# A change to a kernel

A Trainium2 kernel in Tile for eight cores. Each change is traced through the code before it is run; then its result is given, and at the end why.

## The inputs

From the reference program:

~~~python
kernel_name = 'mk_seq_postln_d1_jaxref_r8_ed8a14'
~~~

The reference program's inputs, by name, type and shape, before any split over the cores:

~~~text
L0_attn_hidden_states: bfloat16 [2, 1024, 512]
L0_attn_Wq: bfloat16 [4096, 512]
L0_attn_Wk: bfloat16 [1024, 512]
L0_attn_Wv: bfloat16 [1024, 512]
L0_attn_Wo: bfloat16 [512, 4096]
L0_ffn_W_base: bfloat16 [512, 512]
L0_ffn_b_base: bfloat16 [512]
L0_ffn_W_router: bfloat16 [8, 512]
L0_ffn_b_router: bfloat16 [8]
L0_ffn_lora_A: bfloat16 [8, 512, 16]
L0_ffn_lora_B: bfloat16 [8, 16, 512]
~~~

## The kernel

This version passes the check below.

~~~python
import numpy as np
import ml_dtypes
import concourse.tile as tile
from concourse import mybir
from concourse.bass import MemoryType
from concourse.libnrt import ArmIdentity
from concourse.replica_groups import get_dma_mask_from_physical
BF = mybir.dt.bfloat16
F32 = mybir.dt.float32
FH = mybir.dt.float16
ACTF = mybir.ActivationFunctionType
ALU = mybir.AluOpType
AX = mybir.AxisListType
P = 128
S = 1024
E = 512
D = 128
NH = 8
NKV = 2
EPS = 1e-5
MASKED = -3e38
L_TINY, L_LOW, L_HIGH = 1e-36, 1e-30, 1e34
GROUPS = [list(range(8))]
def input_shard_spec():
    g = ("core_b", "hbm")
    return {
        "L0_attn_hidden_states": ("core_a", None, None),
        "L0_attn_Wq": (g, None),
        "L0_attn_Wk": (g, None),
        "L0_attn_Wv": (g, None),
        "L0_attn_Wo": (None, g),
    }
def _segments(t):
    q0 = 4 * t
    qs = range(q0, q0 + 4)
    up = [(q + 1, q) for q in qs if q + 1 <= 7]
    lo = [(q - 1, q) for q in qs if q - 1 >= 0]
    rest = {}
    for kb in range(8):
        rest[kb] = [q for q in qs if abs(q - kb) >= 2]
    full, small = (up, lo) if len(up) == 4 else (lo, up)
    by = {n: [k for k in range(8) if len(rest[k]) == n] for n in (1, 2, 3, 4)}
    one = list(by[1])
    k = one.pop()
    banks = [[(kk, q, 1) for kk, q in small] + [(k, rest[k][0], 1)],
             [(kk, rest[kk][0], 2) for kk in by[2]],
             [(kk, q, 1) for kk, q in full]]
    k3 = by[3][0]
    k1 = one.pop()
    banks.append([(k3, rest[k3][0], 3), (k1, rest[k1][0], 1)])
    for kk in by[4]:
        banks.append([(kk, rest[kk][0], 4)])
    where, out = {}, []
    for i, bank in enumerate(banks):
        c = 512 * i
        pieces = []
        for kk, q, n in bank:
            pieces.append((kk, q, n, c))
            for m in range(n):
                where[(kk, q + m)] = c + 128 * m
            c += 128 * n
        assert c == 512 * (i + 1)
        out.append(pieces)
    fullcols, smallcols = (1024, 512), (0, 384)
    masks = {"up": fullcols if full is up else smallcols, "lo": smallcols if full is up else fullcols}
    return out, where, masks
def _consts():
    f = 1.0 / 10000.0 ** (np.arange(0, D, 2, dtype=np.float32) / D)
    ang = np.arange(S, dtype=np.float32)[None, :] * f[:, None]
    cos = np.concatenate([np.cos(ang), np.cos(ang)], 0)
    sin = np.concatenate([np.sin(ang), -np.sin(ang)], 0)
    ident = np.eye(P, dtype=np.float32)
    sel = np.zeros((P, 4, P), np.float32)
    for r in range(8):
        for a in range(16):
            for j in range(4):
                sel[16 * r + a, j, 64 * (r // 4) + 4 * a + j] = 1.0
    small = np.concatenate([ident, 0.25 * ident, sel.reshape(P, 512)], 1)
    return small.astype(ml_dtypes.bfloat16), np.concatenate([cos, sin], 1).astype(np.float16)
def kernel(tc, ins, outs):
    nc = tc.nc
    out = outs[0]
    X, Wq, Wk, Wv, Wo = (ins["L0_attn_" + n] for n in ("hidden_states", "Wq", "Wk", "Wv", "Wo"))
    Wb, bb, Wr, br, LA, LB = (ins["L0_ffn_" + n] for n in ("W_base", "b_base", "W_router", "b_router", "lora_A", "lora_B"))
    small_np, trig_np = _consts()
    smallD = nc.inline_tensor(small_np, name="small_consts")
    trigD = nc.inline_tensor(trig_np, name="trig_consts")
    from contextlib import ExitStack
    with ExitStack() as st:
        cp = st.enter_context(tc.tile_pool(name="const", bufs=1))
        wp = st.enter_context(tc.tile_pool(name="work", bufs=2))
        pp = st.enter_context(tc.tile_pool(name="probs", bufs=2))
        rp = st.enter_context(tc.tile_pool(name="rope", bufs=3))
        dp = st.enter_context(tc.tile_pool(name="dram", bufs=2, space=MemoryType.DRAM))
        ps_s = st.enter_context(tc.psum_pool(name="ps_s", bufs=2))
        ps_o = st.enter_context(tc.psum_pool(name="ps_o", bufs=2))
        ps_m = st.enter_context(tc.psum_pool(name="ps_m", bufs=2))
        small = cp.tile([P, 768], BF, name="small")
        trig = cp.tile([P, 2, S], FH, name="trig")
        xn = cp.tile([P, 8, E], BF, name="xn")
        wk = cp.tile([P, 2, E], BF, name="wk")
        wv = cp.tile([P, 2, E], BF, name="wv")
        wq = cp.tile([P, 3, E], BF, name="wq")
        wr = cp.tile([8, E], BF, name="wr")
        xr = cp.tile([P, 8, E], BF, name="xr")
        rl = cp.tile([P, 4, 136], BF, name="rl")
        lb = cp.tile([P, E], BF, name="lb")
        bbt = cp.tile([P, E], BF, name="bbt")
        brt = cp.tile([P, 8], BF, name="brt")
        xv = X.rearrange("o (b p) e -> p (o b) e", p=P)
        dma = nc.sync.dma_start
        wqv = Wq.rearrange("(b p) e -> p b e", p=P)
        wkv = Wk.rearrange("(b p) e -> p b e", p=P)
        trv = trigD[:, :].rearrange("p (a s) -> p a s", a=2)
        zq = cp.tile([P, 5, 16, 32], BF, name="zq")
        zo = cp.tile([P, 8, 16, 32], BF, name="zo")
        zb = cp.tile([P, 4, 16, 32], BF, name="zb")
        dma(out=small[:, 0:128], in_=smallD[:, 0:128])
        dma(out=xn[:, 0:1, :], in_=xv[:, 0:1, :])
        dma(out=xn[:, 1:2, :], in_=xv[:, 1:2, :])
        dma(out=xn[:, 2:4, :], in_=xv[:, 2:4, :])
        dma(out=wk[:, 0:1, :], in_=wkv[:, 0:1, :])
        dma(out=wq[:, 0:1, :], in_=wqv[:, 0:1, :])
        dma(out=trig[:, :, 0:512], in_=trv[:, :, 0:512])
        dma(out=xn[:, 4:6, :], in_=xv[:, 4:6, :])
        dma(out=xn[:, 6:8, :], in_=xv[:, 6:8, :])
        dma(out=wv[:], in_=Wv.rearrange("(b p) e -> p b e", p=P))
        dma(out=trig[:, :, 512:1024], in_=trv[:, :, 512:1024])
        dma(out=wq[:, 1:3, :], in_=wqv[:, 1:3, :])
        dma(out=wk[:, 1:2, :], in_=wkv[:, 1:2, :])
        dma(out=small[:, 128:768], in_=smallD[:, 128:768])
        with nc.allow_non_contiguous_dma(reason="64-byte runs, off the critical path"):
            for h in range(3, 8):
                for j in range(4):
                    src = Wq[128 * h:128 * h + 128, :].rearrange("(i r) (n j c) -> j r n i c", r=32, j=4, c=32)[j]
                    dma(out=zq[32 * j:32 * j + 32, h - 3, :, :].rearrange("r (n i) c -> r n i c", n=4), in_=src)
            for j in range(4):
                src = Wo.rearrange("(i r) (n j c) -> j r n i c", r=32, j=4, c=32)[j]
                for n in range(8):
                    dma(out=zo[32 * j:32 * j + 32, n, :, :], in_=src[:, n])
            for j in range(4):
                src = Wb.rearrange("(i r) (n j c) -> j r n i c", r=32, j=4, c=32)[j]
                for n in range(4):
                    dma(out=zb[32 * j:32 * j + 32, n, :, :], in_=src[:, n])
        dma(out=wr[:], in_=Wr[:, :])
        dma(out=lb[:], in_=LB.rearrange("e r o -> (e r) o"))
        dma(out=bbt[:], in_=bb.rearrange("(o e) -> o e", o=1).to_broadcast([P, E]))
        dma(out=brt[:], in_=br.rearrange("(o e) -> o e", o=1).to_broadcast([P, 8]))
        with nc.allow_non_contiguous_dma(reason="lora A rows are 32 bytes"):
            for c in range(4):
                dma(out=rl[:, c, 8:136].rearrange("p (e r) -> p e r", e=8),
                    in_=LA[:, 128 * c:128 * (c + 1), :].rearrange("e p r -> p e r"))
        for t in range(2):
            dma(out=xr[:, 4 * t:4 * t + 4, :].rearrange("m j e -> m (j e)"), in_=X[0, 512 * t:512 * t + 512, :].rearrange("(m j) e -> m (j e)", j=4))
        ident, qident = small[:, 0:128], small[:, 128:256]
        esel = [small[:, 256 + 128 * j:384 + 128 * j] for j in range(4)]
        cos, sin = trig[:, 0, :], trig[:, 1, :]
        ones = cp.tile([P, P], BF, name="ones")
        nc.vector.memset(ones[:], 1.0)
        ones32 = cp.tile([P, P], F32, name="ones32")
        nc.vector.memset(ones32[:], 1.0)
        invk = cp.tile([P, 8], F32, name="invk")
        for k in range(8):
            nc.gpsimd.memset(invk[:, k:k + 1], 1.0 / (k + 1))
        eps = cp.tile([P, 1], F32, name="eps")
        nc.vector.memset(eps[:], EPS)
        avg = cp.tile([P, P], BF, name="avg")
        nc.gpsimd.memset(avg[:], 1.0 / E)
        nc.scalar.preload_act_table_set("natural_log_exp_and_others")
        zero8 = cp.tile([P, 8], F32, name="zero8")
        nc.gpsimd.memset(zero8[:], 0.0)
        xT = cp.tile([P, 4, S], BF, name="xT")
        wkT = cp.tile([P, 2, 4, 128], BF, name="wkT")
        wvT = cp.tile([P, 4, 256], BF, name="wvT")
        wqT = cp.tile([P, 8, 4, 128], BF, name="wqT")
        woT = cp.tile([P, 8, E], BF, name="woT")
        wbT = cp.tile([P, 4, E], BF, name="wbT")
        kT = cp.tile([P, 2, S], FH, name="kT")
        vx = cp.tile([P, 8, 2, 130], BF, name="vx")
        nc.gpsimd.memset(vx[:, :, :, 128:129], 1.0)
        def act_copy(dst, src):
            nc.scalar.copy(dst, src)
        def dve_copy(dst, src):
            nc.vector.tensor_copy(dst, src)
        def x_transpose(b, n, copy, pool, tag):
            pt = pool.tile([P, 4, n * 128], BF, tag=tag, name="ptx0")
            for i in range(n):
                for c in range(4):
                    nc.tensor.transpose(pt[:, c, 128 * i:128 * i + 128], xn[:, b + i, 128 * c:128 * c + 128], ident)
            copy(xT[:, :, 128 * b:128 * (b + n)], pt[:])
        def keep_warm(pool, tag, n):
            scratch = pool.tile([P, 128], F32, tag=tag, name="scratch")
            for _ in range(n):
                nc.tensor.matmul(scratch[:], lhsT=ones[:], rhs=ones[:], start=True, stop=True)
        def w_transpose(dst, src, copy, pool=None, tag="m"):
            pt = (pool or ps_m).tile([P, 4, 128], BF, tag=tag, name="ptw")
            for c in range(4):
                nc.tensor.transpose(pt[:, c, :], src[:, 128 * c:128 * c + 128], ident)
            copy(dst, pt[:])
        def wv_transpose():
            pt = ps_m.tile([P, 4, 256], BF, tag="m", name="ptv")
            for b in range(2):
                for c in range(4):
                    nc.tensor.transpose(pt[:, c, 128 * b:128 * b + 128], wv[:, b, 128 * c:128 * c + 128], ident)
            act_copy(wvT[:], pt[:])
        def block_transpose(dst, z):
            nc.vector.transpose(dst, z)
        def rope(dst, src_ps, t0, n, eng=None, late=False):
            raw = rp.tile([P, n], FH, tag="raw", name="raw")
            nc.scalar.copy(raw[:], src_ps)
            def rotate():
                m2 = rp.tile([P, n], FH, tag="m2", name="m2")
                nc.vector.tensor_mul(m2[0:64, :], raw[64:128, :], sin[64:128, t0:t0 + n])
                nc.vector.tensor_mul(m2[64:128, :], raw[0:64, :], sin[0:64, t0:t0 + n])
                m1 = rp.tile([P, n], FH, tag="m1", name="m1")
                (eng or nc.gpsimd).tensor_mul(m1[:], raw[:], cos[:, t0:t0 + n])
                nc.vector.tensor_add(dst, m1[:], m2[:])
            if late:
                return rotate
            rotate()
        def k_proj(kv, t, eng=None, late=False):
            kp = ps_m.tile([P, 512], F32, tag="m", name="kp")
            for c in range(4):
                nc.tensor.matmul(kp[:], lhsT=wkT[:, kv, c, :], rhs=xT[:, c, 512 * t:512 * t + 512], start=c == 0, stop=c == 3)
            return rope(kT[:, kv, 512 * t:512 * t + 512], kp[:], 512 * t, 512, eng, late)
        def v_proj(b, copy):
            vp = ps_o.tile([P, 2, 256], F32, tag="o", name="vp")
            for i in range(2):
                for c in range(4):
                    nc.tensor.matmul(vp[:, i, :], lhsT=xT[:, c, 128 * (b + i):128 * (b + i) + 128], rhs=wvT[:, c, :], start=c == 0, stop=c == 3)
            copy(vx[:, b:b + 2, :, 0:128], vp[:].rearrange("p b (k d) -> p b k d", k=2))
        units = [(t, h) for t in range(2) for h in range(NH)]
        NU = len(units)
        qTs, prs, ons, attnT = {}, {}, {}, {}
        for t in range(2):
            attnT[t] = wp.tile([P, NH, 512], BF, tag="attnT", name="attnT")
        def q_proj(u):
            t, h = units[u]
            qp = ps_m.tile([P, 512], F32, tag="m", name="qp")
            for c in range(4):
                nc.tensor.matmul(qp[:], lhsT=wqT[:, h, c, :], rhs=xT[:, c, 512 * t:512 * t + 512], start=c == 0, stop=c == 3)
            qTs[u] = rp.tile([P, 512], FH, tag="qT", name="qT")
            rope(qTs[u][:], qp[:], 512 * t, 512)
        lall = cp.tile([P, 2, NH, 4], F32, name="lall")
        SCALE = float(1.0 / np.sqrt(D))
        plans = [_segments(t) for t in range(2)]
        nbias = cp.tile([P, 1], F32, name="nbias")
        sq = cp.tile([P, 2], F32, name="sq")
        def stand_in_sums():
            for i, src in enumerate((qTs[0][:, 0:256], kT[:, 0, 0:256])):
                nc.vector.tensor_reduce(sq[:, i:i + 1], src, axis=AX.X, op=ALU.add, apply_absolute_value=True)
        def stand_in():
            sps = ps_m.tile([P, 2], F32, tag="m", name="sps")
            nc.tensor.matmul(sps[:], lhsT=ones32[:], rhs=sq[:], start=True, stop=True)
            sqs = cp.tile([P, 2], F32, name="sqs")
            nc.vector.tensor_copy(sqs[:], sps[:])
            nc.vector.tensor_scalar(nbias[:], sqs[:, 0:1], sqs[:, 1:2], -6.2 * np.pi / 2 / (256.0 * P) ** 2, op0=ALU.mult, op1=ALU.mult)
        sps_tiles = {}
        def s_mm(u, g):
            t, h = units[u]
            banks, where, masks = plans[t]
            if g == 0:
                prs[u] = pp.tile([P, 3584], BF, tag="pr", name="pr")
            bs = banks[2 * g:2 * g + 2]
            sp = ps_s.tile([P, 1024], F32, tag="s", name="sp")
            for pieces in bs:
                for kb, q, n, c in pieces:
                    o = c - 1024 * g
                    nc.tensor.matmul(sp[:, o:o + 128 * n], lhsT=kT[:, h // 4, 128 * kb:128 * kb + 128],
                                     rhs=qTs[u][:, 128 * (q - 4 * t):128 * (q - 4 * t + n)], start=True, stop=True)
            sps_tiles[u, g] = (sp, 512 * len(bs))
        def s_exp(u, g):
            t, h = units[u]
            masks = plans[t][2]
            pr = prs[u]
            sp, w = sps_tiles.pop((u, g))
            nc.scalar.activation(pr[:, 1024 * g:1024 * g + w], sp[:, 0:w], ACTF.Exp, bias=nbias[:], scale=SCALE)
            for kind, sgn in (("up", 1), ("lo", -1)):
                c0, w0 = masks[kind]
                if c0 // 1024 == g:
                    v = pr[:, c0:c0 + w0].rearrange("p (n q) -> p n q", q=128)
                    nc.gpsimd.affine_select(out=v, in_=v, pattern=[[0, w0 // 128], [-sgn, 128]], compare_op=ALU.is_ge, fill=0.0, base=0, channel_multiplier=sgn)
        def s_group(u, g):
            s_mm(u, g)
            s_exp(u, g)
        ops = {}
        def av(u, j):
            t, h = units[u]
            where = plans[t][1]
            if j % 2 == 0:
                ops[u] = ps_o.tile([P, 2, 130], F32, tag="o", name="op")
            if j == 0:
                ons[u] = rp.tile([P, 4, 128], BF, tag="on", name="on")
            op_ = ops[u]
            q = 4 * t + j
            kbs = sorted((kb for kb in range(8) if kb != q), key=lambda kb: (abs(kb - q) == 1, where[(kb, q)]))
            for i, kb in enumerate(kbs):
                c = where[(kb, q)]
                nc.tensor.matmul(op_[:, j % 2, 0:129], lhsT=prs[u][:, c:c + 128], rhs=vx[:, kb, h // 4, 0:129], start=i == 0, stop=i == 6)
            if j % 2:
                l = lall[:, t, h, j - 1:j + 1]
                nc.vector.tensor_scalar(l, op_[:, :, 128], L_TINY, None, op0=ALU.max)
                r = rp.tile([P, 2], F32, tag="r", name="r")
                nc.vector.reciprocal(r[:], l)
                on, src, rb = ons[u][:, j - 1:j + 1, :], op_[:, :, 0:128], r[:].unsqueeze(2)
                if u < NU - 2:
                    on = ons[u][:].rearrange("p j d -> p (j d)").rearrange("p (d j r) -> p j d r", d=4, j=4)[:, j - 1:j + 1]
                    src, rb = src.rearrange("p j (r d) -> p j d r", d=4), rb.unsqueeze(3)
                nc.vector.tensor_tensor(on, src, rb.to_broadcast(list(src.shape)), op=ALU.mult)
        def t_attn(u, j0=0, n=4):
            t, h = units[u]
            if u < NU - 2:
                z = rp.tile([P, 512], BF, tag="z", name="z")
                block_transpose(z[:], ons[u][:].rearrange("p j d -> p (j d)"))
                zd = dp.tile([32, 16, 4, 32], BF, tag="zd", name="zd")
                with nc.allow_non_contiguous_dma(reason="64-byte runs, off the critical path"):
                    for g in range(4):
                        nc.sync.dma_start(out=zd[:, :, g, :], in_=z[32 * g:32 * g + 32, :].rearrange("r (n q) -> r n q", n=16))
                return lambda: nc.sync.dma_start(out=attnT[t][:, h, :], in_=zd[:].rearrange("r (d j) g q -> (r d) (j g q)", d=4))
            pt = ps_m.tile([P, n, 128], BF, tag="m", name="pta")
            for i in range(n):
                nc.tensor.transpose(pt[:, i, :], ons[u][:, j0 + i, :], ident)
            nc.vector.tensor_copy(attnT[t][:, h, 128 * j0:128 * (j0 + n)], pt[:].rearrange("p n q -> p (n q)"))
        recv, ys = {}, {}
        def wo_mm(t, j, yp, hs, first, resid=True):
            if first:
                nc.tensor.matmul(yp, lhsT=qident, rhs=xr[:, 4 * t + j, :], start=True, stop=False)
            for h in hs:
                nc.tensor.matmul(yp, lhsT=attnT[t][:, h, j:512:4], rhs=woT[:, h, :], start=h == 0 and not resid, stop=h == NH - 1)
        def add_residual(t, j, yp):
            nc.vector.scalar_tensor_tensor(ys[t][:, j, :], in0=xr[:, 4 * t + j, :], scalar=0.25, in1=yp, op0=ALU.mult, op1=ALU.add)
        def wo_block(t, j):
            if j == 0:
                ys[t] = wp.tile([P, 4, E], BF, tag="ys", name="ys")
            yp = ps_m.tile([P, E], F32, tag="m", name="yp")
            wo_mm(t, j, yp[:], range(NH), False, False)
            add_residual(t, j, yp[:])
        def exchange(t, pieces=1):
            rc = wp.tile([P, 4, E], BF, tag="recv", name="rc")
            n = 4 // pieces
            parts = [slice(n * i, n * i + n) for i in range(pieces)]
            with tc.collective(replica_groups=GROUPS, shared_outs=[rc[:, p] for p in parts], sems=pieces) as cc:
                incs = [cc.remote_dma_broadcast_einops(rc[:, p], ys[t][:, p], remote_sem=sem, rearrange="R (S a) j e -> S (R a) j e")
                        for sem, p in zip(cc.sems, parts)]
                for sem, inc, p in zip(cc.sems, incs, parts):
                    cc.wait_inc(sem, inc, acquire=[rc[:, p]])
            recv[t] = rc
        def center(w, lo, hi):
            mp = ps_m.tile([P, hi - lo], F32, tag="m", name="mp")
            for c in range(4):
                nc.tensor.matmul(mp[:], lhsT=avg[:], rhs=w[:, c, lo:hi], start=c == 0, stop=c == 3)
            nc.vector.tensor_tensor(w[:, :, lo:hi], w[:, :, lo:hi], mp[:].unsqueeze(1).to_broadcast([P, 4, hi - lo]), op=ALU.subtract)
        def gather_to_root(t, oh):
            ov = out[:, 512 * t:512 * t + 512, :].rearrange("b (s p) e -> b p s e", p=64)
            near = wp.tile([P, 3, 2, 256], BF, tag="near", name="near", bufs=1)
            far = wp.tile([P, 4, 2, 256], BF, tag="far", name="far", bufs=1)
            arms = [ArmIdentity(k, n=128) for k in range(128)]
            with tc.collective(replica_groups=GROUPS, shared_outs=[near[:], far[:]], sems=2) as cc:
                for arm in tc.SwitchCoreId([mybir.EngineType.Pool, mybir.EngineType.SP, mybir.EngineType.Activation], n=128):
                    rank = arm.logical % 8
                    chip = {a.logical % 8: a.pa for a in arms if a.logical // 8 == arm.logical // 8}
                    mask = {r: get_dma_mask_from_physical(chip[r].phys, chip[0].phys) for r in range(1, 8)}
                    if rank:
                        for i in range(2):
                            dst, sem = (near[:, rank - 1, i, :], cc.sems[0]) if rank < 4 else (far[:, rank - 4, i, :], cc.sems[1])
                            cc.remote_dma(dst, oh[i][:], remote_sem=sem, pid=chip[0].pnc, routing_id=chip[0].rid, dma_engine_mask=mask[rank])
                        continue
                    queues = (nc.sync, nc.scalar)
                    for i in range(2):
                        queues[i].dma_start(out=ov[:, :, 0, 256 * i:256 * i + 256], in_=oh[i][:])
                    cc.wait_entry_barrier(synchronizes=[near[:], far[:]])
                    for buf, sem, r0, n in ((near, cc.sems[0], 1, 3), (far, cc.sems[1], 4, 4)):
                        cc.wait_inc(sem, 2 * sum(mask[r0 + i].bit_count() for i in range(n)), acquire=[buf[:]])
                        for b in range(2):
                            queues[b].dma_start(out=ov[b, :, r0:r0 + n, :],
                                                in_=buf[64 * b:64 * b + 64, :, :, :].rearrange("p g i e -> p g (i e)"))
        def ffn(t, last=False):
            rc = recv[t]
            halves = ((0, 256), (256, 512)) if last else ((0, 512),)
            hps = [(ps_s if last else ps_m).tile([P, hi - lo], F32, tag="s" if last else "m", name="hp") for lo, hi in halves]
            pt = ps_m.tile([P, 4, 128], F32, tag="m", name="ptx")
            for js in ((0, 1), (2, 3)) if last else (range(4),):
                for hp, (lo, hi) in zip(hps, halves):
                    for j in js:
                        nc.tensor.matmul(hp[:], lhsT=esel[j], rhs=rc[:, j, lo:hi], start=j == 0, stop=j == 3)
                for c in range(4):
                    for j in js:
                        cols = [v.rearrange("p (b k) -> p b k", b=2)[:, :, j:64:4] for v in (pt[:, c, :], esel[j])]
                        nc.tensor.matmul(cols[0], lhsT=rc[:, j, 128 * c:128 * c + 128], rhs=cols[1], start=True, stop=True)
            stats = wp.tile([P, 2, 6], F32, tag="st", name="stats")
            for i, hp in enumerate(hps):
                nc.vector.bn_stats(stats[:, i, :], hp[:])
            mv = wp.tile([P, 2], F32, tag="mv", name="mv")
            nc.vector.bn_aggr(mv[:], stats[:, 0:len(halves), :])
            hT = wp.tile([P, 4, 128], BF, tag="hT", name="hT")
            nc.scalar.copy(hT[:], pt[:])
            lv = wp.tile([P, 3], F32, tag="lv", name="lv")
            nc.scalar.activation(lv[:, 0:1], mv[:, 1:2], ACTF.Ln, bias=eps[:])
            nc.scalar.activation(lv[:, 1:2], lv[:, 0:1], ACTF.Exp, scale=-0.5)
            if not last:
                hb = wp.tile([P, E], BF, tag="hb", name="hb", bufs=1)
                nc.scalar.copy(hb[:], hps[0][:])
            yield
            bps = []
            def base(stage):
                for i, (lo, hi) in enumerate(halves):
                    if stage == 0:
                        bps.append(ps_o.tile([P, hi - lo], F32, tag="o", name="bp"))
                    bp = bps[i]
                    if stage == 0:
                        for j in range(4 if last else 1):
                            nc.tensor.matmul(bp[:], lhsT=esel[j] if last else ident, rhs=(rc[:, j] if last else hb)[:, lo:hi], start=j == 0, stop=False)
                    if stage == 1 + i or (stage == 1 and not last):
                        for c in range(4):
                            nc.tensor.matmul(bp[:], lhsT=hT[:, c, :], rhs=wbT[:, c, lo:hi], start=False, stop=False)
                    if stage == 3:
                        nc.tensor.matmul(bp[:], lhsT=dstd[:], rhs=bbt[:, lo:hi], start=False, stop=False)
            if last:
                base(0)
            lp = ps_m.tile([P, 8], F32, tag="m", name="lp")
            for c in range(4):
                nc.tensor.matmul(lp[:], lhsT=hT[:, c, :], rhs=rl[:, c, 0:8], start=c == 0, stop=c == 3)
            ap = ps_m.tile([P, 128], F32, tag="m", name="ap")
            for c in range(4):
                nc.tensor.matmul(ap[:], lhsT=rl[:, c, 8:136], rhs=hT[:, c, :], start=c == 0, stop=c == 3)
            if last:
                base(1)
            ah = wp.tile([P, 128], F32, tag="ah", name="ah")
            nc.scalar.copy(ah[:], ap[:])
            nc.scalar.activation(lv[:, 2:3], lv[:, 0:1], ACTF.Exp, scale=0.5)
            dstd = wp.tile([P, P], BF, tag="dstd", name="dstd")
            nc.scalar.activation(dstd[:], ident, ACTF.Copy, scale=lv[:, 2:3])
            lg = wp.tile([P, 8], F32, tag="lg", name="lg")
            nc.vector.scalar_tensor_tensor(lg[:], in0=lp[:], scalar=lv[:, 1:2], in1=brt[:], op0=ALU.mult, op1=ALU.add)
            srt = wp.tile([P, 8], F32, tag="srt", name="srt")
            nc.vector.max(srt[:], lg[:])
            cum = wp.tile([P, 8], F32, tag="cum", name="cum")
            nc.vector.tensor_tensor_scan(cum[:], srt[:], zero8[:], -1.0, op0=ALU.add, op1=ALU.add)
            cnd = wp.tile([P, 8], F32, tag="cnd", name="cnd")
            tau = wp.tile([P, 1], F32, tag="tau", name="tau")
            nc.vector.tensor_tensor_reduce(cnd[:], cum[:], invk[:], 1.0, MASKED, op0=ALU.mult, op1=ALU.max, accum_out=tau[:])
            wt = wp.tile([P, 8, 16], BF, tag="wt", name="wt")
            nc.vector.tensor_scalar(wt[:], lg[:].unsqueeze(2).to_broadcast([P, 8, 16]), tau[:], 0.0, op0=ALU.subtract, op1=ALU.max)
            ev = wp.tile([P, 1], F32, tag="ev", name="ev")
            nc.vector.tensor_scalar(ev[:], mv[:, 1:2], EPS, EPS, op0=ALU.add, op1=ALU.mult)
            yield
            pt2 = ps_m.tile([P, 128], BF, tag="m", name="pt2")
            nc.tensor.transpose(pt2[:], wt[:].rearrange("p e r -> p (e r)"), ident)
            if last:
                base(2)
                base(3)
            hwT = wp.tile([P, 128], BF, tag="hwT", name="hwT")
            nc.vector.tensor_tensor(hwT[:], ah[:], pt2[:], op=ALU.mult)
            yield
            if not last:
                base(0)
                base(1)
                base(3)
            st2 = wp.tile([P, 2, 6], F32, tag="st2", name="st2")
            for i, (lo, hi) in enumerate(halves):
                nc.tensor.matmul(bps[i][:], lhsT=hwT[:], rhs=lb[:, lo:hi], start=False, stop=True)
            for i in range(len(halves)):
                nc.vector.bn_stats(st2[:, i, :], bps[i][:])
            mv2 = wp.tile([P, 2], F32, tag="mv", name="mv2")
            nc.vector.bn_aggr(mv2[:], st2[:, 0:len(halves), :])
            rs = wp.tile([P, 1], F32, tag="rs", name="rs")
            nc.scalar.activation(rs[:], mv2[:, 1:2], ACTF.Ln, bias=ev[:])
            nc.scalar.activation(rs[:], rs[:], ACTF.Exp, scale=-0.5)
            if last:
                nb = wp.tile([P, 1], F32, tag="nb", name="nb")
                oh = [wp.tile([P, 256], BF, tag=f"oh{i}", name="oh") for i in range(2)]
                nc.vector.scalar_tensor_tensor(nb[:], in0=mv2[:, 0:1], scalar=-1.0, in1=rs[:], op0=ALU.mult, op1=ALU.mult)
                nc.vector.tensor_scalar(oh[0][:], bps[0][:], mv2[:, 0:1], rs[:], op0=ALU.subtract, op1=ALU.mult)
                nc.scalar.activation(oh[1][:], bps[1][:], ACTF.Identity, bias=nb[:], scale=rs[:])
                gather_to_root(t, oh)
                return
            o = wp.tile([P, E], BF, tag="ot", name="ot")
            nc.vector.tensor_scalar(o[:], bps[0][:], mv2[:, 0:1], rs[:], op0=ALU.subtract, op1=ALU.mult)
            ev_ = wp.tile([P, 8, E], BF, tag="every", name="every")
            with tc.collective(replica_groups=GROUPS, shared_outs=[ev_[:]], sems=1) as cc:
                (sem,) = cc.sems
                inc = cc.remote_dma_broadcast_einops(ev_[:], o[:], remote_sem=sem, repeat="R p e -> S p R e")
                cc.wait_inc(sem, inc, acquire=[ev_[:]])
            yield
            ov = out[:, 512 * t:512 * t + 512, :].rearrange("b (s p) e -> b p s e", p=64)
            for b in range(2):
                nc.sync.dma_start(out=ov[b], in_=ev_[64 * b:64 * b + 64, :, :])
        flag = cp.tile([P, 1], mybir.dt.int32, name="flag")
        def check_sums():
            lv = lall[:].rearrange("p t h j -> p (t h j)")
            ok = cp.tile([P, 2, 64], F32, name="ok")
            cnt = cp.tile([P, 1], F32, name="cnt")
            cntb = cp.tile([P, 1], BF, name="cntb")
            nc.vector.tensor_scalar(ok[:, 0, :], lv, L_LOW, None, op0=ALU.is_ge)
            nc.vector.scalar_tensor_tensor(ok[:, 1, :], in0=lv, scalar=L_HIGH, in1=ok[:, 0, :], op0=ALU.is_le, op1=ALU.mult, accum_out=cnt[:])
            nc.vector.tensor_copy(cntb[:], cnt[:])
            call = cp.tile([P, 8, 1], BF, name="call")
            with tc.collective(replica_groups=GROUPS, shared_outs=[call[:]], sems=1) as cc:
                (sem,) = cc.sems
                inc = cc.remote_dma_broadcast_einops(call[:], cntb[:], remote_sem=sem, repeat="R p f -> S p R f")
                cc.wait_inc(sem, inc, acquire=[call[:]])
            return call
        def set_flag(call):
            fp = ps_m.tile([P, 8], F32, tag="m", name="fp")
            nc.tensor.matmul(fp[:], lhsT=ones[:], rhs=call[:].rearrange("p r f -> p (r f)"), start=True, stop=True)
            low = cp.tile([P, 1], F32, name="low")
            nc.vector.tensor_reduce(low[:], fp[:], axis=AX.X, op=ALU.min)
            nc.vector.tensor_scalar(flag[:], low[:], 64.0 * P - 0.5, None, op0=ALU.is_lt)
        def true_max_attention(t, h):
            qp = ps_m.tile([P, 512], F32, tag="m", name="qpf")
            for c in range(4):
                nc.tensor.matmul(qp[:], lhsT=wqT[:, h, c, :], rhs=xT[:, c, 512 * t:512 * t + 512], start=c == 0, stop=c == 3)
            qT = rp.tile([P, 512], FH, tag="qT", name="qTf")
            rope(qT[:], qp[:], 512 * t, 512)
            kv = h // 4
            for j in range(4):
                q = 4 * t + j
                sp = ps_s.tile([P, S], F32, tag="s", name="spf")
                for i in range(2):
                    nc.tensor.matmul(sp[:, 512 * i:512 * i + 512], lhsT=qT[:, 128 * j:128 * j + 128], rhs=kT[:, kv, 512 * i:512 * i + 512], start=True, stop=True)
                sc = wp.tile([P, S], F32, tag="scf", name="scf")
                nc.vector.tensor_copy(sc[:], sp[:])
                nc.gpsimd.memset(sc[:, 128 * q:128 * q + 128], MASKED)
                for kb, sgn in ((q - 1, -1), (q + 1, 1)):
                    if 0 <= kb < 8:
                        v = sc[:, 128 * kb:128 * kb + 128]
                        nc.gpsimd.affine_select(out=v, in_=v, pattern=[[sgn, 128]], compare_op=ALU.is_ge, fill=MASKED, base=0, channel_multiplier=-sgn)
                nm = wp.tile([P, 2], F32, tag="nmf", name="nmf")
                nc.vector.reduce_max(nm[:, 0:1], sc[:], axis=AX.X)
                nc.vector.tensor_scalar(nm[:, 1:2], nm[:, 0:1], -SCALE, None, op0=ALU.mult)
                pr = wp.tile([P, S], BF, tag="prf", name="prf")
                ls = wp.tile([P, 2], F32, tag="lsf", name="lsf")
                nc.scalar.activation(pr[:], sc[:], ACTF.Exp, bias=nm[:, 1:2], scale=SCALE, accum_out=ls[:, 0:1])
                nc.vector.reciprocal(ls[:, 1:2], ls[:, 0:1])
                nc.vector.tensor_scalar(pr[:], pr[:], ls[:, 1:2], None, op0=ALU.mult)
                pt = ps_m.tile([P, 8, 128], BF, tag="m", name="ptf")
                for kb in range(8):
                    nc.tensor.transpose(pt[:, kb, :], pr[:, 128 * kb:128 * kb + 128], ident)
                prT = wp.tile([P, 8, 128], BF, tag="prTf", name="prTf")
                nc.vector.tensor_copy(prT[:], pt[:])
                op_ = ps_o.tile([P, 128], F32, tag="o", name="opf")
                for kb in range(8):
                    nc.tensor.matmul(op_[:], lhsT=vx[:, kb, kv, 0:128], rhs=prT[:, kb, :], start=kb == 0, stop=kb == 7)
                nc.vector.tensor_copy(attnT[t][:, h, 128 * j:128 * j + 128], op_[:])
        def fallback():
            for t in range(2):
                for h in range(NH):
                    true_max_attention(t, h)
                for j in range(4):
                    wo_block(t, j)
                exchange(t)
                for _ in ffn(t):
                    pass
        def fillers(u):
            out_ = []
            if u < 5:
                block_transpose(wqT[:, u + 3, :, :].rearrange("p c d -> p (c d)"), zq[:, u, :, :].rearrange("p i c -> p (i c)"))
            if u == 1:
                out_.append(lambda: k_proj(1, 0))
            if u == 2:
                out_.append(lambda: k_proj(1, 1))
            if 2 <= u <= 9:
                block_transpose(woT[:, u - 2, :], zo[:, u - 2, :, :].rearrange("p i c -> p (i c)"))
            if 8 <= u <= 11:
                block_transpose(wbT[:, u - 8, :], zb[:, u - 8, :, :].rearrange("p i c -> p (i c)"))
            if u == 7:
                def f2():
                    pr_ = ps_m.tile([P, 4, 8], BF, tag="m", name="pr_")
                    for c in range(4):
                        nc.tensor.transpose(pr_[:, c, :], wr[:, 128 * c:128 * c + 128], ident[0:8, 0:8])
                    nc.vector.tensor_copy(rl[:, :, 0:8], pr_[:])
                out_.append(f2)
            if u == 8:
                out_.append(lambda: center(rl, 0, 136))
            if u == 10 or u == 11:
                out_ += [lambda j=j: wo_block(0, j) for j in (2 * u - 20, 2 * u - 19)]
            if 12 <= u <= 13:
                out_ += [lambda i=i: center(wbT, 128 * i, 128 * i + 128) for i in (2 * u - 24, 2 * u - 23)]
            return out_
        with tc.manual_schedule(engines={mybir.EngineType.PE, mybir.EngineType.DVE, mybir.EngineType.SP}):
            keep_warm(ps_o, "o", 22)
            x_transpose(0, 1, act_copy, ps_m, "m")
            x_transpose(1, 1, dve_copy, ps_m, "m")
            x_transpose(2, 2, dve_copy, ps_s, "s")
            w_transpose(wkT[:, 0, :, :], wk[:, 0, :], act_copy)
            w_transpose(wqT[:, 0, :, :], wq[:, 0, :], dve_copy)
            rotate = k_proj(0, 0, nc.vector, late=True)
            x_transpose(4, 2, dve_copy, ps_s, "s")
            rotate()
            q_proj(0)
            x_transpose(6, 2, act_copy, ps_s, "s")
            wv_transpose()
            stand_in_sums()
            keep_warm(ps_o, "o", 8)
            rotate = k_proj(0, 1, late=True)
            s_mm(0, 0)
            v_proj(0, act_copy)
            stand_in()
            s_exp(0, 0)
            rotate()
            w_transpose(wqT[:, 1, :, :], wq[:, 1, :], dve_copy)
            w_transpose(wqT[:, 2, :, :], wq[:, 2, :], dve_copy)
            v_proj(2, act_copy)
            s_group(0, 1)
            q_proj(1)
            w_transpose(wkT[:, 1, :, :], wk[:, 1, :], dve_copy)
            s_group(0, 2)
            v_proj(4, act_copy)
            s_group(0, 3)
            q_proj(2)
            v_proj(6, dve_copy)
            fillers(0)
            gen, reads = None, []
            for u in range(1, NU):
                fl = fillers(u)
                s_group(u, 0)
                if u == 12:
                    exchange(0)
                    gen = ffn(0)
                if u >= 1:
                    av(u - 1, 0)
                s_group(u, 1)
                if u >= 2:
                    reads.append(t_attn(u - 2))
                if len(reads) > 1:
                    reads.pop(0)()
                if u >= 1:
                    av(u - 1, 1)
                if u + 2 < NU:
                    q_proj(u + 2)
                s_group(u, 2)
                if u >= 14:
                    next(gen, None)
                for f in fl[:1]:
                    f()
                if u >= 1:
                    av(u - 1, 2)
                s_group(u, 3)
                if u >= 9:
                    reads.pop(0)()
                if u == 13 or u == 14:
                    next(gen, None)
                for f in fl[1:]:
                    f()
                if u >= 1:
                    av(u - 1, 3)
            for _ in gen:
                pass
            ys[1] = wp.tile([P, 4, E], BF, tag="ys", name="ys")
            L = NU - 1
            yt = [ps_s.tile([P, E], F32, tag="s", name="ya") for j in range(2)]
            for j in range(2):
                wo_mm(1, j, yt[j][:], range(NH - 2), j % 2, j % 2)
            t_attn(L - 1)
            av(L, 0)
            av(L, 1)
            for j in range(2):
                wo_mm(1, j, yt[j][:], [NH - 2], False)
            yt.append(ps_m.tile([P, E], F32, tag="m", name="yb"))
            wo_mm(1, 2, yt[2][:], range(NH - 1), False, False)
            av(L, 2)
            av(L, 3)
            t_attn(L, 0, 2)
            yt.append(ps_o.tile([P, E], F32, tag="o", name="yc"))
            wo_mm(1, 3, yt[3][:], range(4), True)
            t_attn(L, 2, 2)
            wo_mm(1, 3, yt[3][:], range(4, NH - 1), False)
            for j in range(4):
                wo_mm(1, j, yt[j][:], [NH - 1], False)
            for j in range(4):
                if j % 2:
                    act_copy(ys[1][:, j, :], yt[j][:])
                else:
                    add_residual(1, j, yt[j][:])
            exchange(1, 2)
            call = check_sums()
            keep_warm(ps_o, "o", 26)
            gen = ffn(1, last=True)
            next(gen, None)
            next(gen, None)
            next(gen, None)
            for _ in gen:
                pass
            set_flag(call)
        bad = nc.values_load(flag[0:1, 0:1], min_val=0, max_val=1)
        with tc.If(bad != 0):
            fallback()
~~~

## The check

Each version is built for the chip and then run in the instruction-level simulator with its race detector on. The run must end, and the outputs must be finite and agree with the reference within bounds. A version can fail by a data race, a semaphore race, a deadlock, NaN or inf, wrong values, a read of memory that it has not written, or a refusal by the build. The simulator fills memory that was never written with NaN and refuses most reads of bytes that still belong to an earlier tile. Tile gives a tile its slot at its first write; tiles of one tag take their slots in the order in which the code first writes them, while other ready work may be reordered; a deadlock over slots is found when the kernel is built.

## Change 1, to the kernel above

~~~diff
--- before.py
+++ after.py
@@ -114,7 +114,9 @@
         trv = trigD[:, :].rearrange("p (a s) -> p a s", a=2)
         zq = cp.tile([P, 5, 16, 32], BF, name="zq")
         zo = cp.tile([P, 8, 16, 32], BF, name="zo")
-        zb = cp.tile([P, 4, 16, 32], BF, name="zb")
+        wbn, zb = xn[:, 0:4, :], xn[:, 4:8, :].rearrange("p n (i c) -> p n i c", c=32)
+        wbm = cp.tile([P, 4], F32, name="wbm")
+        wbD = dp.tile([E, E], BF, name="wbD")
         dma(out=small[:, 0:128], in_=smallD[:, 0:128])
         dma(out=xn[:, 0:1, :], in_=xv[:, 0:1, :])
         dma(out=xn[:, 1:2, :], in_=xv[:, 1:2, :])
@@ -138,10 +140,7 @@
                 src = Wo.rearrange("(i r) (n j c) -> j r n i c", r=32, j=4, c=32)[j]
                 for n in range(8):
                     dma(out=zo[32 * j:32 * j + 32, n, :, :], in_=src[:, n])
-            for j in range(4):
-                src = Wb.rearrange("(i r) (n j c) -> j r n i c", r=32, j=4, c=32)[j]
-                for n in range(4):
-                    dma(out=zb[32 * j:32 * j + 32, n, :, :], in_=src[:, n])
+        dma(out=wbn, in_=Wb.rearrange("(b p) e -> p b e", p=P))
         dma(out=wr[:], in_=Wr[:, :])
         dma(out=lb[:], in_=LB.rearrange("e r o -> (e r) o"))
         dma(out=bbt[:], in_=bb.rearrange("(o e) -> o e", o=1).to_broadcast([P, E]))
@@ -345,6 +344,16 @@
                 for sem, inc, p in zip(cc.sems, incs, parts):
                     cc.wait_inc(sem, inc, acquire=[rc[:, p]])
             recv[t] = rc
+        def center_base(b):
+            wc = wp.tile([P, E], BF, tag="wc", name="wc")
+            nc.scalar.activation(wc[:], wbn[:, b, :], ACTF.Copy, scale=1.0 / E, accum_out=wbm[:, b:b + 1])
+            nc.gpsimd.tensor_scalar(wc[:], wbn[:, b, :], wbm[:, b:b + 1], None, op0=ALU.subtract)
+            nc.sync.dma_start(out=wbD[128 * b:128 * b + 128, :], in_=wc[:])
+        def base_strips(j):
+            src = wbD[:].rearrange("(i r) (n j c) -> j r n i c", r=32, j=4, c=32)[j]
+            with nc.allow_non_contiguous_dma(reason="64-byte runs, off the critical path"):
+                for n in range(4):
+                    nc.sync.dma_start(out=zb[32 * j:32 * j + 32, n, :, :], in_=src[:, n])
         def center(w, lo, hi):
             mp = ps_m.tile([P, hi - lo], F32, tag="m", name="mp")
             for c in range(4):
@@ -561,8 +570,8 @@
                 out_.append(lambda: k_proj(1, 1))
             if 2 <= u <= 9:
                 block_transpose(woT[:, u - 2, :], zo[:, u - 2, :, :].rearrange("p i c -> p (i c)"))
-            if 8 <= u <= 11:
-                block_transpose(wbT[:, u - 8, :], zb[:, u - 8, :, :].rearrange("p i c -> p (i c)"))
+            if 10 <= u <= 13:
+                block_transpose(wbT[:, u - 10, :], zb[:, u - 10, :, :].rearrange("p i c -> p (i c)"))
             if u == 7:
                 def f2():
                     pr_ = ps_m.tile([P, 4, 8], BF, tag="m", name="pr_")
@@ -574,8 +583,10 @@
                 out_.append(lambda: center(rl, 0, 136))
             if u == 10 or u == 11:
                 out_ += [lambda j=j: wo_block(0, j) for j in (2 * u - 20, 2 * u - 19)]
-            if 12 <= u <= 13:
-                out_ += [lambda i=i: center(wbT, 128 * i, 128 * i + 128) for i in (2 * u - 24, 2 * u - 23)]
+            if 3 <= u <= 4:
+                out_ += [lambda b=b: center_base(b) for b in (2 * u - 6, 2 * u - 5)]
+            if 6 <= u <= 9:
+                out_.append(lambda: base_strips(u - 6))
             return out_
         with tc.manual_schedule(engines={mybir.EngineType.PE, mybir.EngineType.DVE, mybir.EngineType.SP}):
             keep_warm(ps_o, "o", 22)
@@ -607,8 +618,8 @@
             s_group(0, 2)
             v_proj(4, act_copy)
             s_group(0, 3)
+            v_proj(6, act_copy)
             q_proj(2)
-            v_proj(6, dve_copy)
             fillers(0)
             gen, reads = None, []
             for u in range(1, NU):
@@ -650,12 +661,12 @@
             L = NU - 1
             yt = [ps_s.tile([P, E], F32, tag="s", name="ya") for j in range(2)]
             for j in range(2):
-                wo_mm(1, j, yt[j][:], range(NH - 2), j % 2, j % 2)
+                wo_mm(1, j, yt[j][:], range(NH - 3), j % 2, j % 2)
             t_attn(L - 1)
             av(L, 0)
             av(L, 1)
             for j in range(2):
-                wo_mm(1, j, yt[j][:], [NH - 2], False)
+                wo_mm(1, j, yt[j][:], [NH - 3, NH - 2], False)
             yt.append(ps_m.tile([P, E], F32, tag="m", name="yb"))
             wo_mm(1, 2, yt[2][:], range(NH - 1), False, False)
             av(L, 2)
~~~

### Trace

1. The hunks, in order.
- Declarations: the `zb` tile goes. `wbn` becomes a view of `xn[:, 0:4, :]` and `zb` a view of `xn[:, 4:8, :]`. New are `wbm` [128, 4] F32 and a DRAM tile `wbD` [512, 512].
- Loads: sixteen strip DMAs from `Wb` to `zb` go. One `dma(out=wbn, in_=Wb.rearrange("(b p) e -> p b e", p=P))` takes their place in the load section.
- New `center_base(b)`: ACT, Pool and an SP store, tag `wc`. New `base_strips(j)`: four SP loads from `wbD` to `zb`.
- `fillers`: `wbT` transposes move from u = 8..11 to 10..13; `center(wbT, ..)` goes; `center_base` comes at u = 3, 4 and `base_strips` at u = 6..9.
- Prologue: `v_proj(6, act_copy)` now stands ahead of `q_proj(2)`.
- Tail: the first `wo_mm` takes heads 0..4 instead of 0..5, and the second takes 5 and 6.

2. The aliased view `wbn`. Are the bytes of `xn` dead when `Wb` lands there? asks about the overwrite; the accesses to `xn[:, 0:4, :]` up to the `x_transpose` calls, in the order in which the code issues them, are these.
- `dma(out=xn[:, 0:1, :], ...)`, `dma(out=xn[:, 1:2, :], ...)` and `dma(out=xn[:, 2:4, :], ...)` write blocks 0..3 of X.
- `dma(out=wbn, in_=Wb...)` runs as plain code in the load section, just before `dma(out=wr[:], ...)`. It is in no lambda and in no function called later.
- `x_transpose(0, 1, ...)`, `x_transpose(1, 1, ...)` and `x_transpose(2, 2, ...)` are called inside `with tc.manual_schedule(...)`, much further down. They read `xn[:, b + i, 128 * c:128 * c + 128]` for blocks 0..3.
The `def x_transpose` lies between, but a definition issues nothing.

3. What does that order mean to the machine? Dependencies are taken from the tile access history as instructions are traced. The `Wb` DMA follows the X loads as a write after a write, and the transposes follow the `Wb` DMA as reads after a write. Each transpose of blocks 0..3 must therefore wait for the `Wb` data. No edge runs from those transposes to the DMA, because the DMA was traced first.

The extent by hand: `Wb` viewed as "(b p) e -> p b e" is [128, 4, 512], which covers all of `xn[:, 0:4, :]`, 4 × 512 × 2 = 4096 bytes per partition. No X byte of blocks 0..3 survives.
- First trip: `x_transpose(0, 1)` puts the transpose of `Wb` rows 0..127 into `xT[:, :, 0:128]`.
- Middle: block 1 puts rows 128..255 into columns 128..255.
- Last: `x_transpose(2, 2)` puts rows 256..511 into columns 256..511.

4. Does any line reload X there? The later writers of `xn` are the `base_strips` loads, which touch blocks 4..7 only. `xr` holds X for the residual in another tile and does not feed `xT`. So `xT[:, :, 0:512]` holds `W_base` transposed. It feeds `k_proj(0, 0)`, `k_proj(1, 0)`, `v_proj(0)`, `v_proj(2)` and `q_proj` for all t = 0 units. Half of the keys and values are wrong for every query, and all queries of the first half are wrong. This is the finding: finite inputs in the wrong place.

5. Could the fallback repair it? `true_max_attention` reads the same `xT`, `kT` and `vx`, so it would compute on the same wrong columns.

6. Could it be inf or NaN first? `stand_in` takes its bias from `qTs[0][:, 0:256]` and `kT[:, 0, 0:256]`, which now come from `Wb`. If `Wb` is far smaller than X, the bias is too small for blocks 4..7, and `Exp` overflows only if the scores there exceed about 88. The scale of the inputs is not printed. That outcome is possible, while wrong values hold in either case.

7. `zb` over `xn[:, 4:8, :]`. Its first write is at u = 6, traced after `x_transpose(4, 2)` and `x_transpose(6, 2)` in the prologue. The write-after-read edge points the right way, which closes it.

8. `center_base`. At u = 3 b is 0 and 1; at u = 4 it is 2 and 3. ACT reads `wbn[:, b, :]` with scale 1/512 and sums into the F32 `wbm[:, b:b + 1]`, a row mean over the input features. The removed `center` averaged `wbT` over partitions and c, which is the same axis after the transpose. Pool subtracts it with SBUF operands only, so the ban on GpSimd touching PSUM in the Trainium skill's PSUM page is not met. `wc` has two slots, and its third tile waits for the first store. ACT and Pool need nothing from SP's later entries, so no cycle forms.

9. `base_strips`. All four row blocks are stored by u = 4; strips j = 0..3 load at u = 6..9. The DMA page of the Trainium skill says that the same queue does not order a dependent DMA, so a semaphore is needed; `wbD` is a Tile tile, and the read after write gives that wait. Shapes are [32, 16, 32] on both sides. The lambda holds the argument `u` of its own `fillers` call. The first `wbT` transpose is at u = 10, after all strips, and `ffn(0)` first uses `wbT` in its last stages at u ≥ 14. Lists at u = 7 and 8 have two entries, and both `fl[:1]` and `fl[1:]` run.

10. Tail and prologue. `wo_mm` for j = 0 opens with start at h = 0; j = 1 opens with the `qident` matmul. Heads 0..4, then 5 and 6, then 7 are each added once. `v_proj(6, act_copy)` uses tag "o" and `q_proj(2)` tag "m", so the swap crosses no slot order. SBUF loses the 4 KiB `zb` and gains two 1 KiB `wc` slots and 16 bytes, so space shrinks.

11. Weighing: no operand is found that the build must refuse, every aliased access is ordered, and no cycle is seen. The certain fault is step 3: the `Wb` load precedes the transposes in the code, so half of `xT` is `W_base` on every schedule. An overflow through the bias is only possible. The forecast is finite outputs that miss the reference.

Verdict before the run: it gives wrong values (chance of passing: 3 in 100).

### Result

The version produced NaN or inf.

~~~text
concourse.bass_interp.WorkerFailure: Worker process crashed during simulation: 1 (exit code 1), 6 (exit code 1)
Worker 1 raised bass_rust.NonfiniteError: dt.float32@sp_1579_set:[[1024, 128], [1, 1024]]_acted has 56 nonfinite elements, 0.042724609375%
(The other workers' errors are in this exception's `raised`, and on stderr.)
~~~

## Trying a fix

Step 3 found this fault and step 6 its overflow: 56 nonfinite values of 128 × 1024, 0.0427 percent, in worker 1's `Exp` over `sp`. The repair must trace `dma(out=wbn, ...)` after the transposes that read blocks 0..3 and before `center_base`.

~~~diff
--- before.py
+++ after.py
@@ -141,5 +141,4 @@
                 for n in range(8):
                     dma(out=zo[32 * j:32 * j + 32, n, :, :], in_=src[:, n])
-        dma(out=wbn, in_=Wb.rearrange("(b p) e -> p b e", p=P))
         dma(out=wr[:], in_=Wr[:, :])
         dma(out=lb[:], in_=LB.rearrange("e r o -> (e r) o"))
@@ -601,4 +600,5 @@
             q_proj(0)
             x_transpose(6, 2, act_copy, ps_s, "s")
+            dma(out=wbn, in_=Wb.rearrange("(b p) e -> p b e", p=P))
             wv_transpose()
             stand_in_sums()
~~~

With the load traced after all four groups of x transposes, it waits for their reads and `xT` again holds only X. SP has no later entry that those transposes need, so no cycle forms, and no space is added. The first reader of `wbn` comes at u = 3. The remaining risk is in `center_base` and the round trip through `wbD`, which ran on no finished version; axes and order agree by hand. Chance of passing: 88 in 100.

The patched version passed the check.

The pass confirms that the load only had to follow the reads of X. The patch cures the fault and keeps the change; it gives up only the `Wb` load's place among the first loads. The version with `center_base` and `wbD` passes in the simulator, not run on a chip. The forecast's "all four groups of x transposes" is false: the prologue calls `x_transpose` five times. Of these, only the three calls over blocks 0..3 read bytes that the load overwrites, so the load has to wait for those reads alone.

## Why change 1 failed

Tile orders conflicting accesses to the same bytes as the code issues them, and it does not know which data a reader was meant to see. A view of an older tile is safe only if its load is issued after the last read of the old data. Before the change `zb` was its own tile, and nothing rewrote `xn`.

A chip would be harmed too (not run): the same ordered overwrite gives wrong keys, values and queries.

The trace in hindsight. Steps 2 to 5 found the cause correctly; the weighing went wrong. Step 11 ranked "finite outputs that miss the reference" above the overflow of step 6. An overflow inside `s_exp` stops the run before any output is compared, so the question was only whether it occurs.

The input scale is not printed, so the overflow could not be proved. The code does hint at it: `nbias` is a shift of about 6.2 typical scores, and `L_HIGH` with `check_sums` and `fallback` guards against a bad shift. A kernel built this way expects scores that a far smaller shift may not contain.

The pass of the patched version bears out steps 7 to 10, though it tested no hunk alone.

To carry over. When a buffer becomes a view of an older tile, compare the place where its load is issued with the last read of the old data, not with the place where helpers are defined. If the corrupted data also sets an exponent's bias, weigh overflow ahead of wrong outputs.
